# A change to a kernel

A Trainium2 kernel in raw Bass for eight cores. Each change is traced through the code before it is run; then its result is given, and at the end why.

## The inputs

From the reference program:

~~~python
kernel_name = 'mk_prb_d1_jaxref_1024_64761f'
def setup_inputs(seed: int = 0):
    np.random.seed(seed)
    _w = jnp.asarray
    def _L0_attn_setup():
        import jax, jax.numpy as jnp
        import numpy as np
        key = jax.random.key(seed)
        ks = jax.random.split(key, 5)
        B, T, D = (4, 4096, 1024)
        x = jax.random.normal(ks[0], (B, T, D), dtype=jnp.float32)
        Wqkv = jax.random.normal(ks[1], (D, 3 * D), dtype=jnp.float32) * D ** (-0.5)
        bqkv = jax.random.normal(ks[2], (3 * D,), dtype=jnp.float32) * 0.02
        Wout = jax.random.normal(ks[3], (D, D), dtype=jnp.float32) * D ** (-0.5)
        bout = jax.random.normal(ks[4], (D,), dtype=jnp.float32) * 0.02
        return {'x': x, 'Wqkv': Wqkv, 'bqkv': bqkv, 'Wout': Wout, 'bout': bout}
    _L0_attn_in = _L0_attn_setup()
    def _L0_ffn_setup():
        import jax, jax.numpy as jnp
        import numpy as np
        D_IN, D_HID = (1024, 4096)
        def _ternary(key, shape):
            return jax.random.randint(key, shape, -1, 2).astype(jnp.float32)
        def _tlin(x, w, s):
            return jnp.einsum('bsi,oi->bso', x, w) * s
        key = jax.random.key(seed)
        ks = jax.random.split(key, 12)
        inv = lambda fan: 1.0 / np.sqrt(fan).astype(np.float32)
        return {'x': jax.random.normal(ks[0], (4, 2048, D_IN), dtype=jnp.float32), 'w1_w': _ternary(ks[1], (D_HID, D_IN)), 'w1_s': jax.random.uniform(ks[2], (D_HID,), dtype=jnp.float32) * inv(D_IN), 'w2_w': _ternary(ks[3], (D_HID, D_IN)), 'w2_s': jax.random.uniform(ks[4], (D_HID,), dtype=jnp.float32) * inv(D_IN), 'h1_w': _ternary(ks[5], (D_HID, D_HID)), 'h1_s': jax.random.uniform(ks[6], (D_HID,), dtype=jnp.float32) * inv(D_HID), 'h2_w': _ternary(ks[7], (D_HID, D_HID)), 'h2_s': jax.random.uniform(ks[8], (D_HID,), dtype=jnp.float32) * inv(D_HID), 'w3_w': _ternary(ks[9], (D_IN, D_HID)), 'w3_s': jax.random.uniform(ks[10], (D_IN,), dtype=jnp.float32) * inv(D_HID)}
    _L0_ffn_in = _L0_ffn_setup()
    _d = {
        "L0_attn_x": _L0_attn_in["x"],
        "L0_attn_Wqkv": _L0_attn_in["Wqkv"],
        "L0_attn_bqkv": _L0_attn_in["bqkv"],
        "L0_attn_Wout": _L0_attn_in["Wout"],
        "L0_attn_bout": _L0_attn_in["bout"],
        "L0_ffn_w1_w": _L0_ffn_in["w1_w"],
        "L0_ffn_w1_s": _L0_ffn_in["w1_s"],
        "L0_ffn_w2_w": _L0_ffn_in["w2_w"],
        "L0_ffn_w2_s": _L0_ffn_in["w2_s"],
        "L0_ffn_h1_w": _L0_ffn_in["h1_w"],
        "L0_ffn_h1_s": _L0_ffn_in["h1_s"],
        "L0_ffn_h2_w": _L0_ffn_in["h2_w"],
        "L0_ffn_h2_s": _L0_ffn_in["h2_s"],
        "L0_ffn_w3_w": _L0_ffn_in["w3_w"],
        "L0_ffn_w3_s": _L0_ffn_in["w3_s"],
    }
    _x0 = _d["L0_attn_x"]
    _d["L0_attn_x"] = jax.random.normal(jax.random.fold_in(jax.random.key(seed), 1), (4, 4096, 1024), dtype=_x0.dtype)
    del _x0
    return _d
~~~

## The kernel

This version passes the check below. Parts that the changes do not touch are left out, as marked.

~~~python
import numpy as np
import ml_dtypes
import concourse.bass as bass
import concourse.mybir as mybir
from concourse.bass_utils import run_bass_kernel_spmd
from contextlib import ExitStack
F32 = mybir.dt.float32
BF16 = mybir.dt.bfloat16
F16 = mybir.dt.float16
AF = mybir.ActivationFunctionType
ALU = mybir.AluOpType
B, T, D, H = 4, 4096, 1024, 4096
NCORES = 8
TT = 1024
DC = D // 128
HC = H // 128
EPS = 1e-5
f32 = np.float32
NCH = 32
ROWLEN = 1028
# ... lines 21 to 27 stand in the diff
LAYER_GROUPS = [16, 16, 4]
LAYER_BASE = [0, 16, 32]
NG = 36
OPERAND = [
    {1: 0, 2: 2, 3: 5, 4: 6, 5: 1, 6: 3, 7: 4},
    {1: 7, 2: 9, 3: 10, 4: 3, 5: 8, 6: 0, 7: 1},
    {1: 2, 2: 4, 3: 6, 4: 0, 5: 5, 6: 7, 7: 8},
]
RESULT = [{11: 7, 12: 8, 21: 9, 22: 10}, {11: 2, 12: 5, 21: 4, 22: 6}]
NR = 9
WO_TILES = {u: [] for u in range(16)}
for n, u in enumerate([1, 2, 3, 4, 5, 5, 6, 7, 8, 8, 9, 10, 11, 11, 12, 13]):
    WO_TILES[u].append(n)
class Ring:
    def __init__(self):
        self.items = []
        self.at = {}
    def add(self, key):
        self.at[key] = len(self.items)
        self.items.append(key)
def ring_order():
    ring = Ring()
    for u in range(4):
        ring.add(("q", 0, u))
    for u in (3, 2, 1, 0):
        ring.add(("v", 0, u))
    ring.add(("bias", 0, 0))
    for t in range(2):
        for u in range(16):
            ring.add(("w1", t, u))
            ring.add(("w2", t, u))
            ring.add(("sw", t, u))
        for g in range(NG):
            for part in ("S1", "A11", "A21", "A22", "A12"):
                ring.add((part, t, g))
    return ring
def row_width(i):
    return (DC - i) * 128 + 1
def indent(i):
    return INDENT if row_width(i) % 512 == 1 else 0
def row_parts(i):
    ends = [e for e in range(512 - indent(i), row_width(i), 512)] + [row_width(i)]
    return list(zip([0] + ends, ends))
def psum_order():
    place, before, last = {}, {}, {}
    def use(key, *banks):
        place[key] = banks
        before[key] = []
        for b in banks:
            if last.get(b) is not None and last[b] not in before[key]:
                before[key].append(last[b])
# ... lines 79 to 95 stand in the diff
        use(("row", 0, i), *banks)
    use(("kv", 0, 0), 2, 3)
    n = 0
    for m, j in enumerate(KV_ORDER):
        for kind in ("Y", "Z") if j else ("Y",):
            use((kind, 0, j), *pair((0, 2, 3)[n % 3]))
            n += 1
    use(("chain", 0, 0), 0, 1)
    use(("chain", 0, 1), 2, 3)
    use(("second", 0, 0), 4, 5)
    use(("fifth", 0, 0), 6, 7)
    return place, before
def build_program():
    nc = bass.Bass("TRN2", target_bir_lowering=False, dynamic_dma_scratch_size=4096)
    x_hbm = nc.dram_tensor("x_fm", [D, T // 2], F32, kind="ExternalInput").ap()
    xt_hbm = nc.dram_tensor("x_tm", [T, D], F32, kind="ExternalInput").ap()
    bias_h = nc.dram_tensor("bias_kv", [128, 2048], F32, kind="ExternalInput").ap()
    wqkv = nc.dram_tensor("wqkv_t", [12, 128, 2048], F32, kind="ExternalInput").ap()
    wkt = nc.dram_tensor("wkt", [4, 128, 2052], F32, kind="ExternalInput").ap()
    wout = nc.dram_tensor("wout_t", [4, 128, 2048], F32, kind="ExternalInput").ap()
    w1 = nc.dram_tensor("w1_t", [16, 128, 2048], F32, kind="ExternalInput").ap()
    w2 = nc.dram_tensor("w2_t", [16, 128, 2048], F32, kind="ExternalInput").ap()
    h1 = nc.dram_tensor("h1_t", [64, 128, 2048], F32, kind="ExternalInput").ap()
    h2 = nc.dram_tensor("h2_t", [64, 128, 2048], F32, kind="ExternalInput").ap()
    w3 = nc.dram_tensor("w3_t", [16, 128, 2048], F32, kind="ExternalInput").ap()
    consts = nc.dram_tensor("consts", [128, 168], F32, kind="ExternalInput").ap()
    ones_h = nc.dram_tensor("ones_eye", [128, 384], F16, kind="ExternalInput").ap()
    out_h = nc.dram_tensor("out_fm", [D, T // 2], F32, kind="ExternalOutput").ap()
    part_h = nc.dram_tensor("part_fm", [D, T // 2], F32).ap()
    xn1_h = nc.dram_tensor("xn1", [128, DC * TT], F16).ap()
    RING = ring_order()
    PLACE, BEFORE = psum_order()
    with ExitStack() as ctx:
# ... lines 129 to 137 left out
        ps = en(nc.psum_tensor("ps", [128, 4096], F32))
        BK, BV, BO, S1C, S2C, H1C, H2C, S3C = 8, 16, 24, 32, 64, 96, 128, 160
        def block(b, lo=0, n=8192):
            return blk[:, b * 8192 + lo:b * 8192 + lo + n]
        def chunk(b, c, n=1):
            return block(b, c * 512, n * 512)
        def f32_at(b, lo, n):
            return block(b, lo // 2, 2 * n).bitcast(F32)
        def at(lo, n):
            return blk[:, lo:lo + n]
# ... lines 148 to 151 left out
        xs = [at(lo, 2048).bitcast(F32) for lo in (33024, 35072, 37120, 39168, 51456, 53504, 65552, 67600)]
        xT = [at(lo, 1024) for lo in (45856, 46880, 47904, 48928, 69648, 70672)]
# ... lines 154 to 161 left out
        mv, rstd, nmr, nsq, root = (small[:, lo:lo + n] for lo, n in ((0, 64), (64, 32), (96, 32), (128, 32), (160, 32)))
        bn = [small[:, 192 + 12 * j:204 + 12 * j] for j in range(2)]
        rsum, bias_sq = small[:, 216:217], small[:, 217:218]
        rsum_h = at(57088, 2)[:, 0:1]
        mrow = {}
        lo = 41216
        for i in range(DC):
            mrow[i] = at(lo, row_width(i))
            lo += row_width(i) + 1
        pbuf = [[at(lo + n * 1024, 1024) for n in range(2)] for lo in (45856, 47904, 52480)]
        qbuf = [block(7), block(8)]
        xn_buf = [block(9), block(10)]
        xo = [f32_at(10, j * 4096, TT) for j in range(4)]
        wo_sb = [block(3, u * 2048, 2048) for u in range(4)]
        temps = {"a": (ta[:, :], tb[:, :], tu[:, :]),
                 "b": tuple(at(51456 + j * 1024, 1024).bitcast(F32) for j in range(3))}
        x_sums = [block(4), block(10)]
        pt = [f32_at(1, j * 2048, 512) for j in range(8)]
        ot = [f32_at(3, j * 2048, 512) for j in range(8)]
        def sil(t, q):
            lo = 6144 + (11, 12, 21, 22).index(q) * 512
            return x_sums[t][:, lo:lo + 512]
        def x_part(c, h):
            return xn_buf[0].rearrange("p (c t) -> p c t", c=DC)[:, c:c + 4, h * 512:(h + 1) * 512]
        def x_sum(t, n):
            return x_sums[t][:, (n - 2) * 2048:(n - 1) * 2048].rearrange("p (c t) -> p c t", c=4)
        def rows(buf, c, n=TT):
            return buf[:, c * n:(c + 1) * n]
        def slot(pos, n=2048):
            return ring[:, (pos % NR) * 2048:(pos % NR) * 2048 + n]
# ... lines 192 to 203 stand in the diff
        s_x = [sem(f"s_x{j}") for j in range(NXS)]
# ... lines 205 to 211 stand in the diff
        s_xo = [sem(f"s_xo{j}") for j in range(4)]
        s_po = [sem(f"s_po{j}") for j in range(4)]
        s_save = sem("s_save")
        s_load = sem("s_load")
        s_pt = [sem(f"s_pt{j}") for j in range(8)]
        s_ot = [sem(f"s_ot{j}") for j in range(8)]
        s_nrm, s_wo, s_row, s_Y, s_Z, s_kv = sem("s_nrm"), sem("s_wo"), sem("s_row"), sem("s_Y"), sem("s_Z"), sem("s_kv")
        s_mm = {kind: sem("s_mm_" + kind) for kind in ("k", "q")}
        s_W = {k: sem(f"s_W{k}") for k in range(1, 8)}
        s_first, s_u2, s_U3 = sem("s_first"), sem("s_u2"), sem("s_U3")
        s_d = {q: sem(f"s_d{q}") for q in (11, 12, 22)}
        s_sil = {q: sem(f"s_sil{q}") for q in (11, 12, 21, 22)}
        s_h = {q: sem(f"s_h{q}") for q in (11, 12, 21, 22)}
        s_ws, s_xT, s_wot = sem("s_ws"), sem("s_xT"), sem("s_wot")
        s_P = {k: sem(f"s_P{k}") for k in range(1, 8)}
        s_take, s_sqq, s_xt, s_mrow = sem("s_take"), sem("s_sqq"), sem("s_xt"), sem("s_mrow")
        s_vln, s_rstd, s_kln, s_root = sem("s_vln"), sem("s_rstd"), sem("s_kln"), sem("s_root")
        s_qln, s_rq = sem("s_qln"), sem("s_rq")
        s_a = sem("s_a")
        s_g = {q: sem(f"s_g{q}") for q in (11, 12, 21, 22)}
        s_bn, s_ag, s_nmr, s_xr, s_kp = (sem(n) for n in ("s_bn", "s_ag", "s_nmr", "s_xr", "s_kp"))
        s_rs, s_rsh, s_py, s_pz, s_p = sem("s_rs"), sem("s_rsh"), sem("s_py"), sem("s_pz"), sem("s_p")
        s_fold = sem("s_fold")
        s_diag, s_kvc = sem("s_diag"), sem("s_kvc")
        s_qs, s_qk, s_add = sem("s_qs"), sem("s_qk"), sem("s_add")
        s_S = {n: sem(f"s_S{n}") for n in range(1, 5)}
        s_T = {n: sem(f"s_T{n}") for n in range(1, 5)}
        s_b, s_u3, s_c22, s_c21, s_c12 = sem("s_b"), sem("s_u3"), sem("s_c22"), sem("s_c21"), sem("s_c12")
        s_y = {q: sem(f"s_y{q}") for q in (11, 12, 21, 22)}
        def own_tile(g):
            return xn_buf[g // 8 % 2].rearrange("p (c t) -> p c t", c=DC)[:, :, g % 8 * 128:(g % 8 + 1) * 128]
        def group_of(t, layer, j):
            return t * NG + LAYER_BASE[layer] + j
        def where(G):
            t, g = divmod(G, NG)
            layer = 0 if g < 16 else 1 if g < 32 else 2
            return t, layer, g - LAYER_BASE[layer]
        def result_count(G):
            t, layer, j = where(G)
            return t * 32 + LAYER_BASE[layer] + j + 1
        def y_count(G):
            t, layer, j = where(G)
            return t * 4 + j + 1
        def t_count(t, layer, q):
            return t * 12 + layer * 4 + q + 1
# ... lines 257 to 263 stand in the diff
                return s_kq, n + 1
            if kind == "q":
                return s_take, i * DC + n + 1
            if kind == "qn":
                return s_qln, i + 1
            if kind == "row":
                return s_mrow, ROWS.index(n) + 1
            if kind == "Y" and n == 0:
                return s_p, KV_ORDER.index(0) + 1
            if kind in ("Y", "Z"):
                return s_py if kind == "Y" else s_pz, [j for j in KV_ORDER if j].index(n) + 1
            return s_diag, 1
        def unit_count(t, u):
            return t * 16 + u + 1
        def pair_count(w, t, u):
            return 2 * (t * 16 + u) + 1 + "ab".index(w)
        def sum_count(t, u, n):
            return 4 * (t * 16 + u) + n
        def ring_done(pos):
            kind, i, n = RING.items[pos]
            if kind == "q":
                return s_mm["q"], 2 * DC
            if kind == "bias":
                return s_B, DC + 1
            if kind == "v":
                return s_p, {3: 3, 2: 7}.get(n, len(KV_ORDER))
            if kind in ("w1", "w2", "sw"):
                return s_W[3], pair_count("a" if kind == "w1" else "b", i, n)
            if kind == "A11":
# ... lines 293 to 296 left out
        for pos, (kind, _, _) in enumerate(RING.items):
# ... lines 298 to 300 left out
        def landed(eng, key):
            pos = RING.at[key]
            eng.wait_ge(s_w[pos % NR], fills[pos])
            return slot(pos)
        def weight_source(kind, i, n):
# ... lines 306 to 311 left out
            quarter = ("A11", "A21", "A22", "A12").index(kind)
            layer, j = where(n)[1:]
            return (h1, h2, w3)[layer][j * 4 + quarter, :, :]
        def pool_program(po):
# ... lines 316 to 318 left out
            def load(key):
                pos = RING.at[key]
                po.dma_start(out=slot(pos), in_=weight_source(*key)).then_inc(s_w[pos % NR], 16)
            for pos, (kind, i, n) in enumerate(RING.items):
# ... lines 323 to 346 left out
        Y_AT = {key: n for n, key in enumerate(Y)}
# ... lines 348 to 386 left out
            def load_part(n):
                t, j, q = Y[n]
                r, col = y_place(t, j, q)
                sp.dma_start(out=pt[n % 8], in_=part_h[r, col]).then_inc(s_pt[n % 8], 16)
            for t in range(2):
                sp.wait_ge(s_P[7], group_of(t, 1, 15) + 1)
                if t == 0:
                    sp.wait_ge(s_P[2], group_of(0, 1, 15) + 1)
                    sp.dma_start(out=xn_buf[0], in_=xn1_h).then_inc(s_load, 16)
                for n in range(16 * t, 16 * t + 8):
                    load_part(n)
                for n in range(16 * t, 16 * t + 16):
                    _, j, q = Y[n]
                    r, col = y_place(t, j, q)
                    sp.wait_ge(s_y[q], t * 4 + j + 1)
                    if n == len(Y) - 1:
                        sp.dma_start(out=out_h[r, col.start:col.start + 256], in_=ot[n % 8][:, 0:256]
                                     ).then_inc(s_ot[n % 8], 16)
                        sp.wait_ge(s_y[q], t * 4 + j + 2)
                        sp.dma_start(out=out_h[r, col.start + 256:col.stop], in_=ot[n % 8][:, 256:512]
                                     ).then_inc(s_ot[n % 8], 16)
                        continue
                    sp.dma_start(out=out_h[r, col], in_=ot[n % 8]).then_inc(s_ot[n % 8], 16)
                    if n + 8 < 16 * t + 16:
                        load_part(n + 8)
            for j in range(8):
                sp.wait_ge(s_ot[j], 80 if j == (len(Y) - 1) % 8 else 64)
        def pe_program(pe):
            def room(key):
# ... lines 416 to 446 stand in the diff
                out = area(("T", 0, g)).bitcast(F16)
                for c in range(DC):
                    m = pe.transpose(out[:, c * 128:(c + 1) * 128], xt[g][:, c * 128:(c + 1) * 128], eye)
                m.then_inc(s_tp, 1)
            def key_form(g):
                pe.wait_ge(s_ev, g + 1)
                room(("U", 0, g))
                out = area(("U", 0, g))
                for i in range(DC):
                    if g == 0:
                        pe.wait_ge(*taken(("G", 0, i)))
                    if g < 16:
                        left = rows(xn_buf[g // 8], i)[:, g % 8 * 128:(g % 8 + 1) * 128]
                    else:
                        left = xT[g % NXT][:, i * 128:(i + 1) * 128]
                    for b in range(3):
                        lo, hi = max(i * 128, b * 512 - INDENT), min((b + 1) * 512 - INDENT, D + 1)
                        if lo < hi:
                            m = pe.matmul(out[:, INDENT + lo:INDENT + hi], left,
                                          mrow[i][:, lo - i * 128:hi - i * 128],
                                          start=(i == 0), stop=(i == (1, 5, DC - 1)[b]),
                                          skip_group_check=True)
                m.then_inc(s_mm["k"], 1)
            def query(s, oc):
                if s == 0 and oc == 0:
                    for u in range(4):
                        landed(pe, ("q", 0, u))
                room(("q", s, oc))
                for kc in range(DC):
                    w = slot(RING.at[("q", 0, kc // 2)])
                    lo = kc % 2 * 1024 + oc * 128
                    for h, out in enumerate(halves(("q", s, oc))):
                        m = pe.matmul(out, w[:, lo:lo + 128], rows(xn_buf[s], kc)[:, h * 512:(h + 1) * 512],
                                      start=(kc == 0), stop=(kc == DC - 1))
                m.then_inc(s_mm["q"], 1)
            def norm_pair(s, j):
# ... lines 483 to 486 left out
                for h, out in enumerate(halves(("qn", s, 0))):
                    m = pe.matmul(out, ones_b, sq[:, h * 512:(h + 1) * 512], start=(j == 0), stop=(j == 3))
                m.then_inc(s_nrm, 1)
            def gram_row(i):
                room(("row", 0, i))
                out = area(("row", 0, i))
                for g in range(NCH):
                    if i == ROWS[0]:
                        pe.wait_ge(s_xr, g + 1)
                    for lo, hi in row_parts(i):
                        m = pe.matmul(out[:, indent(i) + lo:indent(i) + hi], xt[g][:, i * 128:(i + 1) * 128],
                                      xt[g][:, i * 128 + lo:i * 128 + hi], start=(g == 0), stop=(g == NCH - 1))
                m.then_inc(s_row, 1)
            def bias_part():
                room(("kv", 0, 0))
                for i in range(DC + 1):
                    pe.wait_ge(s_B, i + 1)
                    if i < DC:
                        pe.wait_ge(s_mrow, ROWS.index(i) + 1)
# ... lines 506 to 509 left out
                    for h, out in enumerate(halves(("kv", 0, 0))):
# ... lines 511 to 513 left out
            def sums_of_column(j):
                for kind in ("Y", "Z") if j else ("Y",):
                    room((kind, 0, j))
                    parts = list(range(j + (kind == "Y")))
                    for i in parts:
                        pe.wait_ge(s_mrow, ROWS.index(i) + 1)
                        left = mrow[i][:, (j - i) * 128:(j - i + 1) * 128]
                        for h, out in enumerate(halves((kind, 0, j))):
                            if kind == "Y":
                                right = slot(RING.at[("v", 0, i // 2)])[:, i % 2 * 1024 + h * 512:i % 2 * 1024 + (h + 1) * 512]
# ... lines 524 to 528 left out
            def add_up(m):
                pe.wait_ge(s_p, m + 1)
                part = pbuf[m % 3][0]
                for h, out in enumerate(halves(("kv", 0, 0))):
# ... lines 533 to 535 left out
            def unit_product(w, k, t, u):
                n = "ab".index(w)
                xn = xn_buf[0]
                wt = slot(RING.at[("w1" if w == "a" else "w2", t, u)])
                sw = slot(RING.at[("sw", t, u)])
                out = ps[:, {2: 4, 5: 6, 3: 6}.get(k, 2 * (u % 2)) * 512 + n * 512:][:, 0:512]
                for c in range(4):
# ... lines 543 to 547 left out
                    right = {1: rows(xn, c)[:, 0:512], 2: rows(xn, 4 + c)[:, 0:512], 3: rows(xn, 4 + c)[:, 512:1024],
                             5: rows(xn, c)[:, 512:1024]}.get(k)
                    if right is None:
                        right = x_sums[t][:, {6: 0, 7: 1, 4: 2}[k] * 2048 + c * 512:][:, 0:512]
                    m = pe.matmul(out, left, right, start=(k in (1, 2, 5) and c == 0), stop=(c == 3),
                                  skip_group_check=k not in (1, 2, 5))
# ... lines 554 to 636 left out
            def attention_out(n, u):
                s, oc = divmod(n, DC)
                pe.wait_ge(s_wot, 64)
                w = wo_sb[oc // 2]
# ... lines 641 to 644 left out
                for kc in range(DC):
                    if oc == 0:
                        pe.wait_ge(s_qk, s * DC + kc + 1)
                    for h in range(2):
                        m = pe.matmul(ps[:, (4 + h) * 512:(5 + h) * 512],
                                      w[:, kc * 256 + oc % 2 * 128:kc * 256 + (oc % 2 + 1) * 128],
# ... lines 651 to 653 left out
            def product(k, G, w, first, part=range(16)):
                t, layer, j = where(G)
                for kc in part:
# ... lines 657 to 664 left out
                    m = pe.matmul(bank(k, G), w[:, kc * 128:(kc + 1) * 128], chunk(OPERAND[layer][k], kc),
                                  start=(first and kc == 0), stop=(kc == 15),
                                  skip_group_check=not first)
                if kc == 15:
                    m.then_inc(s_P[k], 1)
            def finish(G):
                t, _, g = G // NG, 0, G % NG
                pe.wait_ge(s_u3, G + 1)
                product(4, G, slot(RING.at[("A22", t, g)]), False)
                pe.wait_ge(s_c22, G + 1)
                pe.wait_ge(s_S[4], G + 1)
                if G == 2 * NG - 1:
                    w = slot(RING.at[("A12", t, g)])
                    for out, lo in zip(last_banks, (0, 256)):
                        for kc in range(16):
                            m = pe.matmul(out, w[:, kc * 128:(kc + 1) * 128],
                                          chunk(OPERAND[2][3], kc)[:, lo:lo + 256], start=(kc == 0), stop=(kc == 15))
                        m.then_inc(s_P[3], 1)
                    return
                product(3, G, slot(RING.at[("A12", t, g)]), False)
# ... lines 685 to 708 left out
                if j == 0:
                    second(G, range(0, 8))
                    if g == 0:
                        pe.wait_ge(s_sil[21], unit_count(t, 15))
                        pe.wait_ge(s_h[21], unit_count(t, 15))
                    fifth(G)
                    sixth(G, w)
                    second(G, range(8, 16))
                else:
                    fifth(G)
                    sixth(G, w)
                    second(G)
                seventh(G)
            def second(G, part=range(16)):
                t, g = divmod(G, NG)
                pe.wait_ge(s_a, G + 1)
                product(2, G, landed(pe, ("A12", t, g)), False, part)
            def fifth(G):
                t, g = divmod(G, NG)
                pe.wait_ge(s_S[1], G + 1)
                if g > 1:
                    pe.wait_ge(s_c12, G - 1)
                product(5, G, slot(RING.at[("S1", t, g)]), True)
            def sixth(G, w):
                pe.wait_ge(s_S[2], G + 1)
                if G % NG > 0:
                    pe.wait_ge(s_c21, G)
                product(6, G, w, True)
            def seventh(G):
                t, g = divmod(G, NG)
# ... lines 739 to 744 stand in the diff
                    transpose_chunk(g + 2)
                key_form(g)
            for s in range(2):
                for oc in range(DC):
                    query(s, oc)
                    if oc in (3, 5, 7):
                        norm_pair(s, oc // 2 - 1)
                    if (s, oc) == (1, 0):
                        norm_pair(0, 3)
            for n, i in enumerate(ROWS):
                gram_row(i)
                if n == 0:
                    norm_pair(1, 3)
            for v in range(4):
                landed(pe, ("v", 0, v))
            bias_part()
            for m, j in enumerate(KV_ORDER):
                sums_of_column(j)
                if m > 1:
                    add_up(m - 2)
            add_up(len(KV_ORDER) - 2)
            for t in range(2):
                hidden1(t)
                for g in range(NG):
                    group(t * NG + g)
                finish(t * NG + NG - 1)
        def act_program(ac):
            def inverse_deviation(m):
                r = rstd[:, 2 * m:2 * m + 2]
                ac.wait_ge(s_ag, 2 * m + 2)
                ac.activation(r, mv[:, 4 * m + 1:4 * m + 4:2], AF.Ln, bias=f32(EPS)).then_inc(s_vln, 1)
                ac.wait_ge(s_vln, m + 1)
                ac.activation(r, r, AF.Exp, scale=f32(-0.5)).then_inc(s_rstd, 1)
            def normalise(g):
                ac.wait_ge(s_nmr, g // 2 + 1)
                ac.activation(xt[g][:, 0:D], xs[g % NXS], AF.Identity, bias=nmr[:, g:g + 1],
# ... lines 781 to 787 stand in the diff
            def take_chunk(g):
                ac.wait_ge(s_tp, g + 1)
                src = area(("T", 0, g)).bitcast(F16).rearrange("p (c t) -> p c t", c=DC)
                if g < 16:
                    dst = own_tile(g)
                else:
                    dst = xT[g % NXT].rearrange("p (c t) -> p c t", c=DC)
                    if g >= 16 + NXT:
                        ac.wait_ge(s_mm["k"], g - NXT + 1)
                ac.activation(dst, src, AF.Identity).then_inc(s_ev, 1)
            def key_roots():
                ac.wait_ge(s_kq, NCH)
                ac.wait_ge(s_bb, 1)
                ac.activation(root, nsq, AF.Ln, bias=bias_sq).then_inc(s_kln, 1)
                ac.wait_ge(s_kln, 1)
                ac.activation(root, root, AF.Exp, scale=f32(-0.25)).then_inc(s_root, 1)
            def query_norm(s):
                ac.wait_ge(s_nrm, s * 4 + 4)
                if s:
                    ac.wait_ge(s_qs, s * DC)
                ac.activation(rq_b, area(("qn", s, 0)), AF.Ln).then_inc(s_qln, 1)
                ac.wait_ge(s_qln, s + 1)
                ac.activation(rq_b, rq_b, AF.Exp, scale=f32(-0.5)).then_inc(s_rq, 1)
            def take_q(s, oc):
                n = s * DC + oc
                J = n // 2
                dst = rows(qbuf[s], oc)
                ac.wait_ge(s_mm["q"], n + 1)
                ac.activation(dst, area(("q", s, oc)), AF.Identity, bias=cst[:, oc:oc + 1]).then_inc(s_take, 1)
                if oc % 2:
# ... lines 818 to 822 left out
                ac.activation(kp_odd if oc % 2 else kp[J % 3], dst, AF.Square).then_inc(s_sqq, 1)
            def take_row(i):
                ac.wait_ge(s_row, ROWS.index(i) + 1)
                ac.activation(mrow[i], area(("row", 0, i))[:, indent(i):indent(i) + row_width(i)], AF.Identity,
                              scale=MSCALE).then_inc(s_mrow, 1)
            def chain(w, t, u):
                n = 2 * (u % 2) + "ab".index(w)
                return ps[:, n * 512:(n + 1) * 512]
# ... lines 831 to 845 left out
            def silu(q, t, u):
                src = {11: temps["a"][0], 12: temps["a"][1], 22: temps["a"][2]}.get(q)
                if q == 21:
                    ac.wait_ge(s_W[4], pair_count("a", t, u))
                    src = chain("a", t, u)
# ... lines 851 to 857 left out
                ac.activation(sil(t, q), src, AF.Silu, scale=cst[:, col:col + 1]).then_inc(s_sil[q], 1)
# ... lines 859 to 880 left out
            def results(G, q, src, after):
                t, layer, j = where(G)
                if layer == 2:
                    return
                n = j if q in (11, 12) else j + 16
                col = (H1C, H2C)[layer] + n
                ac.wait_ge(*after)
                if G == 0 and q == 22:
                    for r in range(4):
                        ac.wait_ge(s_po[r], 64)
                ac.activation(chunk(RESULT[layer][q], j), src, AF.Gelu,
                              scale=cst[:, col:col + 1]).then_inc(s_g[q], 1)
            def rest(G):
                results(G, 22, tu[:, :], (s_c22, G + 1))
                results(G, 21, ta[:, :], (s_c21, G + 1))
            def group(G):
                t, layer, j = where(G)
                g = G % NG
                if g > 0:
                    rest(G - 1)
                if g > 0:
                    ac.wait_ge(s_P[1], G + 1)
                    if where(G - 1)[1] < 2:
                        ac.wait_ge(s_g[21], result_count(G - 1))
                    else:
                        ac.wait_ge(s_y[21], y_count(G - 1))
                    ac.activation(ta[:, :], bank(1, G), AF.Identity).then_inc(s_a, 1)
                    results(G - 1, 12, tb[:, :], (s_c12, G))
                results(G, 11, bank(1, G), (s_P[2], G + 1))
# ... lines 910 to 916 stand in the diff
            normalise(2)
            take_chunk(1)
            for g in range(NCH):
                if g + 3 < NCH:
                    normalise(g + 3)
                if g % 2 == 0 and g // 2 + 2 < NCH // 2:
                    inverse_deviation(g // 2 + 2)
                if g + 2 < NCH:
                    take_chunk(g + 2)
            key_roots()
            ac.wait_ge(s_ini, 16)
            for s in range(2):
                for oc in range(DC):
                    take_q(s, oc)
                    if (s, oc) == (1, 1):
                        query_norm(0)
            for n, i in enumerate(ROWS):
                take_row(i)
                if n == 0:
                    query_norm(1)
            for t in range(2):
                gate(t)
                for g in range(NG):
                    group(t * NG + g)
        def dve_program(ve):
            def measure(g):
                ve.wait_ge(s_x[g % NXS], 16 * (g // NXS + 1))
                if g >= 2:
                    ve.wait_ge(s_ag, g - 1)
                for h in range(2):
                    ve.bn_stats(bn[g % 2][:, 6 * h:6 * h + 6], xs[g % NXS][:, h * 512:(h + 1) * 512]).then_inc(s_bn, 1)
            def aggregate(g):
                ve.wait_ge(s_bn, 2 * g + 2)
                ve.bn_aggr(mv[:, 2 * g:2 * g + 2], bn[g % 2]).then_inc(s_ag, 1)
            def shift(m):
                ve.wait_ge(s_rstd, m + 1)
                ve.scalar_tensor_tensor(nmr[:, 2 * m:2 * m + 2], mv[:, 4 * m:4 * m + 4:2], -1.0, rstd[:, 2 * m:2 * m + 2],
# ... lines 954 to 960 stand in the diff
            def square_sum(g):
                ve.wait_ge(s_mm["k"], g + 1)
                if g == 0:
                    ve.wait_ge(s_fill, 1)
                if g:
                    ve.wait_ge(s_kq, g)
                ve.scalar_tensor_tensor(unread, area(("U", 0, g))[:, INDENT:INDENT + D + 1], 1.0, xt[g][:, 0:D + 1],
                                        ALU.mult, ALU.mult, accum_out=nsq[:, g:g + 1]).then_inc(s_kq, 1)
            def bias_square():
                ve.wait_ge(s_kq, NCH)
                b = landed(ve, ("bias", 0, 0))[:, 0:1024]
                ve.scalar_tensor_tensor(unread[:, 0:1024], b, 1.0, b, ALU.mult, ALU.mult,
                                        accum_out=bias_sq).then_inc(s_bb, 1)
            def scale_chunk(g):
                ve.wait_ge(s_root, 1)
                ve.tensor_scalar(xt[g], xt[g], root[:, g:g + 1], None, ALU.mult).then_inc(s_xr, 1)
            def norm_pair(s, j):
                J = s * 4 + j
                ve.wait_ge(s_sqq, 2 * J + 2)
                ve.tensor_tensor(kp[J % 3], kp[J % 3], kp_odd, ALU.add).then_inc(s_kp, 1)
            def scale_by_norm(s, oc):
                ve.wait_ge(s_rq, s + 1)
                ve.tensor_mul(rows(qbuf[s], oc), rows(qbuf[s], oc), rq_b).then_inc(s_qs, 1)
            def sum_of_roots():
                ve.wait_ge(s_root, 1)
                ve.scalar_tensor_tensor(nsq, root, MSCALE, root, ALU.mult, ALU.mult, accum_out=rsum).then_inc(s_rs, 1)
                ve.wait_ge(s_rs, 1)
                ve.tensor_copy(rsum_h, rsum).then_inc(s_rsh, 1)
            def mix_weights(i):
# ... lines 990 to 1002 left out
                ve.tensor_tensor(mixed[i], slot(RING.at[("v", 0, i // 2)])[:, i % 2 * 1024:(i % 2 + 1) * 1024], bk,
# ... lines 1004 to 1007 left out
            def column_products(m):
# ... lines 1009 to 1011 left out
                left, right = wk[j], slot(RING.at[("v", 0, j // 2)])[:, j % 2 * 1024:(j % 2 + 1) * 1024]
                y, z = area(("Y", 0, j)), area(("Z", 0, j)) if j else None
# ... lines 1014 to 1021 left out
                n = [i for i in KV_ORDER if i].index(j)
# ... lines 1023 to 1028 left out
            def extract_kv():
                ve.wait_ge(s_kv, len(KV_ORDER))
                ve.wait_ge(s_qs, 2 * DC)
                ve.scalar_tensor_tensor(rq_b.rearrange("p (c t) -> p c t", c=DC),
                                        area(("kv", 0, 0)).rearrange("p (c t) -> p c t", c=DC), 1.0 / MSCALE,
# ... lines 1034 to 1038 left out
            def scale_by_kv(s, oc):
                ve.wait_ge(s_kvc, 1)
                ve.tensor_scalar(rows(qbuf[s], oc), rows(qbuf[s], oc), kv_acc[:, oc:oc + 1], None,
# ... lines 1042 to 1061 left out
            def weight_sum(t, u, n):
                return slot(RING.at[("sw", t, u)])[:, (n - 1) * 1024:n * 1024].rearrange("p (k c o) -> p k c o", k=2, c=4)
# ... lines 1064 to 1089 left out
            def add_temp(w, q, t, u):
                j, k, bank_of = {11: (0, 2, 4), 12: (1, 3, 6), 22: (2, 5, 6)}[q]
                n = bank_of + "ab".index(w)
# ... lines 1093 to 1096 left out
                ve.tensor_tensor(tmp, ps[:, n * 512:(n + 1) * 512], tmp, ALU.add).then_inc(s_d[q], 1)
            def gate_quarter(q, t, u):
                if q == 21:
                    n = 2 * (u % 2) + 1
                    src = ps[:, n * 512:(n + 1) * 512]
                    ve.wait_ge(s_W[4], pair_count("b", t, u))
                else:
                    src = temps["b"][(11, 12, 22).index(q)]
# ... lines 1105 to 1108 left out
                ve.scalar_tensor_tensor(chunk(dst, u), src, cst[:, col:col + 1], sil(t, q),
# ... lines 1110 to 1113 left out
            def gate(t):
                for u in range(17):
# ... lines 1116 to 1135 left out
                    if u < 16:
                        add_temp("a", 11, t, u)
                        add_temp("b", 11, t, u)
                        if t == 0 and u == 0:
                            input_sum(0, 4)
                            extract_kv()
                            for oc in range(DC):
                                scale_by_kv(0, oc)
# ... lines 1144 to 1149 left out
                    if t == 0 and u == 1:
                        for oc in range(DC):
                            scale_by_kv(1, oc)
# ... lines 1153 to 1157 left out
            def second_sum(G):
                t, g = divmod(G, NG)
                s1, a11 = slot(RING.at[("S1", t, g)]), slot(RING.at[("A11", t, g)])
# ... lines 1161 to 1163 left out
            def attention_out(n):
# ... lines 1165 to 1167 left out
                ve.scalar_tensor_tensor(xo[n % 4], ps[:, 2048:3072], cst[:, BO + c:BO + c + 1],
# ... lines 1169 to 1216 left out
            def last_output(G):
# ... lines 1218 to 1222 left out
                for i, (src, half) in enumerate(zip(last_banks, (slice(0, 256), slice(256, 512)))):
                    ve.wait_ge(s_P[3], G + 1 + i)
                    ve.scalar_tensor_tensor(ot[n % 8][:, half], src, scale, tb[:, half],
                                            ALU.mult, ALU.add).then_inc(s_y[12], 1)
            def early_sums(G):
# ... lines 1228 to 1232 left out
                s1 = slot(at["S1"])
# ... lines 1234 to 1237 left out
            def group(G):
# ... lines 1239 to 1245 left out
                a11 = slot(RING.at[("A11", t, g)])
# ... lines 1247 to 1266 left out
                ve.tensor_tensor(tb[:, :], bank(6, G), ta[:, :], ALU.add).then_inc(s_b, 1)
                if j == 0:
                    if layer == 0:
                        t_sum(3, t, layer, 3)
                    if layer > 0:
                        ve.wait_ge(s_P[6], G)
                        ve.wait_ge(s_g[21], result_count(G - 1))
                    for q in range(2):
                        t_sum(4, t, layer, q)
                a12 = landed(ve, ("A12", t, g))
                ve.wait_ge(s_P[2], G + 1)
                ve.wait_ge(s_S[2], G + 1)
                ve.tensor_tensor(a12, a12, a11, ALU.subtract).then_inc(s_S[4], 1)
                output(G, 11, bank(1, G), (s_P[2], G + 1))
                if j == 0:
                    for q in range(2, 4):
                        t_sum(4, t, layer, q)
                if layer < 2 and j % 4 == 0 and j > 0:
                    ve.wait_ge(s_g[11], result_count(G - 1))
                    ve.wait_ge(s_g[12], result_count(G - 1))
                    t_sum(1, t, layer + 1, j // 4 - 1)
                if t == 0 and g in (NG - 3, NG - 2):
                    ve.wait_ge(s_load, 16)
                    ve.wait_ge(s_P[3], group_of(0, 1, 15) + 1)
                    for n in (1, 2) if g == NG - 3 else (3, 4):
                        input_sum(1, n)
                if g == NG - 1:
                    rest_22(G)
                    if t == 1:
# ... lines 1296 to 1305 stand in the diff
            aggregate(2)
            aggregate(3)
            take_form(3)
            shift(1)
# ... lines 1310 to 1317 stand in the diff
                if g + 6 < NCH:
                    measure(g + 6)
                if g % 2 == 0 and g // 2 + 2 < NCH // 2:
                    shift(g // 2 + 2)
                square_sum(g)
                if g + 6 < NCH:
                    aggregate(g + 6)
            bias_square()
            for j in range(8):
                for g in range(4 * j, 4 * j + 4):
                    scale_chunk(g)
                norm_pair(*divmod(j, 4))
                if j >= 6:
                    for oc in range(4 * j - 24, 4 * j - 20):
                        scale_by_norm(0, oc)
            sum_of_roots()
            for oc in range(DC):
                scale_by_norm(1, oc)
            for i in range(DC + 1):
                mix_weights(i)
            input_sum(0, 1)
            unit_sums(0, 0)
            for m in range(len(KV_ORDER)):
                column_products(m)
            ve.wait_ge(s_ini, 16)
            input_sum(0, 2)
            input_sum(0, 3)
            for t in range(2):
                gate(t)
# ... lines 1347 to 1405 left out
    for core in range(NCORES):
# ... lines 1407 to 1411 left out
    for core in range(NCORES):
# ... lines 1413 to 1416 left out
~~~

## The check

Each version is built for the chip and then run in the instruction-level simulator with its race detector on. The run must end, and the outputs must be finite and agree with the reference within bounds. A version can fail by a data race, a semaphore race, a deadlock, NaN or inf, wrong values, a read of memory that it has not written, or a refusal by the build. The simulator fills memory that was never written with NaN and refuses most reads of bytes that still belong to an earlier tile.

## Change 1, to the kernel above

~~~diff
--- before.py
+++ after.py
@@ -21,7 +21,10 @@
 NXS = 8
 NXT = 6
 MSCALE = 0.0625
-FORMS = [0, 1, 2, 5, 3, 4, 6, 7]
+FORMS = [1, 0, 6, 7, 2, 5, 3, 4]
+FORMS_ACT, FORMS_DVE = [1, 0, 6, 7], [2, 5, 3, 4]
+FORM_AT = {6: 1, 7: 258, 4: 256}
+WARM = 36
 ROWS = [1, 0, 2, 3, 4, 5, 6, 7]
 INDENT = 256
 KV_ORDER = [6, 0, 7, 1, 5, 2, 4, 3]
@@ -79,17 +82,17 @@
             last[b] = key
     def pair(n):
         return 2 * n, 2 * n + 1
-    for i, banks in zip(FORMS, ((0, 1, 2), (3, 4), (5, 6), (7,), (0, 1), (3, 4), (2,), (5,))):
+    for i, banks in zip(FORMS, ((3, 4), (0, 1, 2), (2,), (2,), (5, 6), (7,), (3, 4), (0, 1))):
         use(("G", 0, i), *banks)
     for g in range(2):
         use(("T", 0, g), 7 - g % 2)
     for g in range(NCH):
         if g + 2 < NCH:
             use(("T", 0, g + 2), 7 - g % 2)
-        use(("U", 0, g), *range(3 * (g % 2), 3 * (g % 2) + 3))
+        use(("U", 0, g), *range(3 - 3 * (g % 2), 6 - 3 * (g % 2)))
     for s in range(2):
         for oc in range(DC):
-            use(("q", s, oc), *pair(oc % 3))
+            use(("q", s, oc), *pair(oc % 3 if s else (2, 0, 1, 2, 0, 1, 2, 1)[oc]))
             if (s, oc) in ((0, 3), (1, 3)):
                 use(("qn", s, 0), 6, 7)
     for i, banks in zip(ROWS, ((0, 1), (2, 3, 4), (6, 7), (0, 1), (2, 3), (5,), (4,), (6,))):
@@ -192,12 +195,15 @@
         def area(key):
             banks = PLACE[key]
             return ps[:, banks[0] * 512:(banks[-1] + 1) * 512]
+        def form_area(i):
+            return area(("G", 0, i))[:, FORM_AT.get(i, 0):]
         def halves(key):
             return [ps[:, b * 512:(b + 1) * 512] for b in PLACE[key]]
         def bank(k, G):
             n = {1: 0, 2: 0, 6: 1, 7: 1, 4: 1}.get(k, 2 + G % 2)
             return ps[:, n * 512:(n + 1) * 512]
         last_banks = [ps[:, b * 512:b * 512 + 256] for b in (4, 5)]
+        idle = slot(8, 512)
         def sem(name):
             return en(nc.semaphore(name))
         s_ini, s_one = sem("s_ini"), sem("s_one")
@@ -205,7 +211,7 @@
         s_kt = [sem(f"s_kt{u}") for u in range(4)]
         s_wk = sem("s_wk")
         s_tp, s_G, s_ev, s_U, s_kq, s_bb = sem("s_tp"), sem("s_G"), sem("s_ev"), sem("s_U"), sem("s_kq"), sem("s_bb")
-        s_form = sem("s_form")
+        s_form, s_idle = sem("s_form"), sem("s_idle")
         s_Bk, s_Bv, s_B, s_kb = sem("s_Bk"), sem("s_Bv"), sem("s_B"), sem("s_kb")
         s_fill = sem("s_fill")
         s_w = [sem(f"s_w{j}") for j in range(NR)]
@@ -257,7 +263,7 @@
         def taken(key):
             kind, i, n = key
             if kind == "G":
-                return (s_U, n + 1) if n < 3 else (s_form, FORMS.index(n) - 2)
+                return (s_U, FORMS_ACT.index(n) + 1) if n in FORMS_ACT else (s_form, FORMS_DVE.index(n) + 1)
             if kind == "T":
                 return s_ev, n + 1
             if kind == "U":
@@ -416,31 +422,31 @@
                 for old in BEFORE[key]:
                     pe.wait_ge(*taken(old))
             def gram_step(i, e):
-                out, width = area(("G", 0, i)), row_width(i)
+                out, width, at_col = form_area(i), row_width(i), FORM_AT.get(i, 0)
                 w = kt[e // 2][:, e % 2 * 1026:e % 2 * 1026 + 1025]
-                for lo in range(0, width, 512):
-                    hi = min(lo + 512, width)
+                ends = [end for end in range(512 - at_col, width, 512)] + [width]
+                for lo, hi in zip([0] + ends, ends):
                     m = pe.matmul(out[:, lo:hi], w[:, i * 128:(i + 1) * 128], w[:, i * 128 + lo:i * 128 + hi],
-                                  start=(e == 0), stop=(e == DC - 1))
-                if e == DC - 1:
-                    m.then_inc(s_G, 1)
+                                  start=(e == 0 and i not in (6, 7)), stop=(e == DC - 1),
+                                  skip_group_check=(i in (0, 6, 7)))
+                if e == DC - 1 and i not in (0, 6):
+                    m.then_inc(s_G, 3 if i == 7 else 1)
             def weights_gram():
                 for u in range(4):
                     pe.wait_ge(s_kt[u], 16)
                     if u < 3:
                         for e in (2 * u, 2 * u + 1):
-                            for i in FORMS[0:4]:
+                            for i in FORMS[0:6]:
                                 gram_step(i, e)
-                for i in FORMS[0:4]:
+                for i in FORMS[0:6]:
                     gram_step(i, 6)
                     gram_step(i, 7)
                 pe.wait_ge(s_one, 16)
-                for n, i in enumerate(FORMS[4:8]):
+                for n, i in enumerate(FORMS[6:8]):
                     room(("G", 0, i))
                     for e in range(DC):
                         gram_step(i, e)
-                    if n < 2:
-                        transpose_chunk(n)
+                    transpose_chunk(n)
             def transpose_chunk(g):
                 pe.wait_ge(s_xt, g + 1)
                 room(("T", 0, g))
@@ -739,6 +745,9 @@
                 pe.wait_ge(s_b, G + 1)
                 pe.wait_ge(s_S[3], G + 1)
                 product(7, G, landed(pe, ("A21", t, g)), False)
+            pe.wait_ge(s_idle, 1)
+            for n in range(WARM):
+                pe.matmul(ps[:, 3584:4096], idle[:, 0:128], idle, start=True, stop=True)
             weights_gram()
             for g in range(NCH):
                 if g + 2 < NCH:
@@ -781,7 +790,7 @@
                               scale=rstd[:, g:g + 1]).then_inc(s_xt, 1)
             def take_form(i):
                 ac.wait_ge(s_G, FORMS.index(i) + 1)
-                src = area(("G", 0, i))
+                src = form_area(i)
                 ac.activation(mrow[i][:, 0:128], src[:, 0:128], AF.Identity)
                 ac.activation(mrow[i][:, 128:row_width(i)], src[:, 128:row_width(i)], AF.Identity,
                               scale=f32(2.0)).then_inc(s_U, 1)
@@ -910,7 +919,7 @@
             inverse_deviation(0)
             normalise(0)
             normalise(1)
-            for i in range(3):
+            for i in FORMS_ACT:
                 take_form(i)
             take_chunk(0)
             inverse_deviation(1)
@@ -954,7 +963,7 @@
                                         ALU.mult, ALU.mult).then_inc(s_nmr, 1)
             def take_form(i):
                 ve.wait_ge(s_G, FORMS.index(i) + 1)
-                src = area(("G", 0, i))
+                src = form_area(i)
                 ve.tensor_copy(mrow[i][:, 0:128], src[:, 0:128])
                 ve.tensor_scalar(mrow[i][:, 128:row_width(i)], src[:, 128:row_width(i)], 2.0, None,
                                  ALU.mult).then_inc(s_form, 1)
@@ -1296,10 +1305,12 @@
                         fold_12(G)
                     rest_21_12(G)
             bias = slot(RING.at[("bias", 0, 0)])
+            ve.memset(idle, 0.0).then_inc(s_idle, 1)
             for g in range(2):
                 measure(g)
                 aggregate(g)
             shift(0)
+            take_form(2)
             take_form(5)
             measure(2)
             measure(3)
@@ -1310,8 +1321,6 @@
             measure(4)
             aggregate(4)
             take_form(4)
-            take_form(6)
-            take_form(7)
             measure(5)
             aggregate(5)
             for g in range(NCH):
~~~

### Trace

**Step 1. Hunks in order.**
- Constants: `FORMS` is reordered. `FORMS_ACT`, `FORMS_DVE`, `FORM_AT` and `WARM = 36` are new.
- `psum_order`: new banks for G, for U (first group 3..5, then 0..2), and for the first eight q keys.
- Helpers: `form_area`, and `idle = slot(8, 512)` in the ring.
- Semaphores: `s_idle` is new.
- `taken`: G keys use `s_U` for ACT forms and `s_form` for DVE forms.
- `gram_step`, `weights_gram`: column offsets, start flags, a `s_G` step of 3, six forms in the first phase and two in the second.
- PE: 36 warm matmuls into columns 3584:4096, which is bank 7.
- ACT and DVE: `take_form` reads `form_area`. ACT takes 1, 0, 6, 7; DVE takes 2, 5, 3, 4. DVE first does a memset of `idle`.

**Step 2. Do the shared banks fit?**
Widths `(DC - i) * 128 + 1` are 1025, 897, 769, 641, 513, 385, 257, 129 for i = 0..7. Row 0 in banks 0..2 uses only column 0 of bank 2. Row 6 at offset 1 uses columns 1..257 of bank 2, and row 7 at 258 uses 258..386. These are disjoint and below 512. Row 4 at 256 over banks 0,1 has ends [256, 513]: pieces at columns 256..511 and 512..768, neither crossing a bank. Row 6 evaluates `range(511, 257, 512)`, which is empty, so one piece; row 7 likewise. Row 0 gives ends 512, 1024, 1025. All bank limits hold.

**Step 3. Do rows 6 and 7 accumulate on garbage?**
They never set `start`. At e=0 the loop order is 1, 0, 6, 7, 2, 5. Row 0's piece (1024, 1025) has `start=True` in bank 2. The Trainium skill's PSUM page says such a matmul clears the bits of the whole 2 KiB bank over the written quadrants, and all 128 output partitions are written here. Row 6 then finds clear bits and overwrites; row 7 the same. From e=1 all three columns sets have their bits set and add. No later start touches bank 2 before the forms are taken. `skip_group_check` covers 0, 6 and 7. The sums are right.

**Step 4. `s_G` counts.**
In the last phase each row does e=6 and e=7. Row 1 gives 1. Rows 0 and 6 give nothing. Row 7 gives +3, total 4. Row 2 gives 5, row 5 gives 6, row 3 gives 7, row 4 gives 8. The waits `FORMS.index(i) + 1` are 1:1, 0:2, 6:3, 7:4, 2:5, 5:6, 3:7, 4:8. Rows 0, 6 and 7 are released together at 4, after the last write to bank 2, so ACT never reads bank 2 while PE writes it. Matmuls complete in program order, so row 7's increment covers rows 0 and 6. All increments come from PE.

Is a step of 3 legal on a compute instruction? The overview says compute semaphores increment by 1, while DMAs use 16. No printed line has another compute step above 1, and no printed line shows the builder refusing one. This is a residual risk for H.

**Step 5. Bank reuse after the first phase.**
G3 on (3,4): `BEFORE` is [G1], `taken` is `s_U >= 1`. T0 on bank 7: before [G5], `s_form >= 2`, since DVE takes 2 then 5. G4 on (0,1): before [G0], `s_U >= 2`. T1 on bank 6: before [G2], `s_form >= 1`. U0 on 3,4,5: before [G3, G2], `s_form >= 3` and 1. U1 on 0,1,2: before [G4, G7], `s_form >= 4` and `s_U >= 4`; G0 and G6 precede G7 on the same ACT queue. The six first-phase forms call no `room`, and among them only 0, 6, 7 share a bank, on the one PE queue. Bank ownership is closed by these waits.

**Step 6. Deadlock over the new order?**
PE: forms, G3 (needs ACT's first take), transpose 0 (`s_xt >= 1`, `s_form >= 2`), G4, transpose 1. ACT: `normalise(0)`, `normalise(1)`, forms 1, 0, 6, 7, `take_chunk(0)`, `inverse_deviation(1)`, `normalise(2)`. DVE: measures and aggregates 0, 1, `shift(0)`, forms 2, 5, measures and aggregates 2, 3, form 3, `shift(1)`, form 4. ACT's `normalise(0)` needs `shift(0)`, which precedes the DVE forms. DVE form 2 needs `s_G` 5, which has no wait on forms. Form 3 needs `s_G` 7, hence ACT's form 1. `shift(1)` needs `s_rstd` 2, so ACT must pass `take_chunk(0)`, which needs transpose 0 and thus form 5, already done. Form 4 needs G4, which needs `s_U` 2. No cycle appears. The memset is first on DVE and waits for nothing, so the warm-up starts.

**Step 7. Query banks.**
For s=0 the pairs are 2,0,1,2,0,1,2,1. q(0,0) on 4,5 follows U30 (even g, banks 3..5). q(0,1) on 0,1 follows U31. q(0,2) on 2,3 follows U31 and U30. q(0,7) on 2,3 follows q(0,5), so it waits `s_take` 6. For s=1, oc=0 on 0,1 follows q(0,4), and oc=1 on 2,3 follows q(0,7). Banks 6,7 stay with `qn`. Readers use `area(("q", s, oc))`, so they follow the table, and later keys draw `BEFORE` from the same `last`.

**Step 8. `mrow` from other engines.**
Rows 6 and 7 move from DVE to ACT, row 2 from ACT to DVE. `key_form(0)` waits for `taken(("G", 0, i))` for every i, using the new lists: row 6 needs `s_U` 3, row 7 `s_U` 4, row 4 `s_form` 4. The rows span 41216 to 45840, clear of `xs` (the lower four buffers ending at 41216, the others from 51456) and `xT` (from 45856). Rows 6 and 7 are now written while PE still reads `kt` for later forms; `kt`'s placement is left out, but earlier code already wrote rows 3, 4 and 6 during such reads, leaving only row 7's 129 columns new. Any left-out wait on `s_U` or the old fifth `s_form` count cannot be seen.

**Step 9. Who else writes `idle`?**
Ring positions 0..3 are q, 4..7 are v, 8 is ("bias", 0, 0), so slot 8 with `NR = 9` is the bias slot. DVE memsets its first 512 columns and PE reads them 36 times. The pool's bias DMA also writes them: `po.dma_start(out=slot(pos), ...)`. Position 8 is the slot's first fill, so the ring itself supplies no earlier occupant to wait for. If the pool issued it with no wait, the memset, the warm reads and the DMA would be unordered, a race.

The pool loop's body, lines 323 to 346, is left out and unchanged, so any wait there on a PE, ACT or DVE event decides this. Bias is first needed in `bias_square`, after `s_kq` reaches 32, so a delayed load is plausible. A wait on anything after the warm-up, such as a transpose count, would order both the memset and the reads. The suspicion stays open.

**Step 10. The warm matmuls.**
`pe.wait_ge(s_idle, 1)` follows the memset, so the bytes are written. Operands are a 128-column stationary and 512 moving columns, one bank of fp32 output. Bank 7 is next used by row 5 with `start=True` at e=0, which clears and overwrites on the same PE queue. No engine reads bank 7 before `s_G` 6.

**Step 11. Weighing.**
Banks, flags, counts and ordering all agree on the printed lines. The riskiest new access is `idle` in the bias slot: `s_idle` orders memset against PE, but the line ordering the bias DMA after them is unseen. If it is missing, B comes first. The step of 3 is the lesser risk, for H. A pass is forecast, with B as the main alternative.

Verdict before the run: it passes the check (chance of passing: 69 in 100).

### Result

The version passed the check.

## Why change 1 passed

A near version failed with a data race:

~~~text
PsumBankConflict: PSUM bank conflict (core 0): Activation READ(ps) and the earlier DVE READ(ps) both use PSUM bank 2, partitions 0-31, and nothing orders them: the earlier instruction is DVE instruction #9 and engine Activation is only synchronized with DVE instructions through #8.
Prior Instruction I-14851 : DVE TensorCopy out=[dt.float16@blk_set+45452:[[90112, 128], [1, 128]]] in=[dt.float32@ps_set+1025:[[4096, 128], [1, 128]]] 
Current Instruction I-19186 : ACT Activation out=[dt.float16@blk_set+41344:[[90112, 128], [1, 897]]] in=[dt.float32@ps_set+128:[[4096, 128], [1, 897]], 0, 2, 0] func=ActivationFunctionType.Identity  update:S[s_U]++1
~~~

From that version to this one:

~~~diff
--- before.py
+++ after.py
@@ -23,5 +23,5 @@
 MSCALE = 0.0625
 FORMS = [1, 0, 6, 7, 2, 5, 3, 4]
-FORMS_ACT, FORMS_DVE = [1, 0, 2], [6, 7, 5, 3, 4]
+FORMS_ACT, FORMS_DVE = [1, 0, 6, 7], [2, 5, 3, 4]
 FORM_AT = {6: 1, 7: 258, 4: 256}
 WARM = 36
@@ -1311,6 +1311,5 @@
                 aggregate(g)
             shift(0)
-            take_form(6)
-            take_form(7)
+            take_form(2)
             take_form(5)
             measure(2)
~~~

Bank 2 is where this could most easily have broken. Column 1024 of row 0 opens it, row 6 sits at column 1 and row 7 at column 258 (`FORM_AT = {6: 1, 7: 258, 4: 256}`). Three forms therefore share one physical bank, and whichever engines read them must not overlap.

The line `FORMS_ACT, FORMS_DVE = [1, 0, 6, 7], [2, 5, 3, 4]`, with DVE's matching `take_form(2)` call, keeps this right: every reader of the forms in bank 2 is on the ACT queue, and DVE's form 2 reads banks 5 and 6. The rise `3 if i == 7 else 1` releases rows 0, 6 and 7 only after PE's last write of these forms to that bank.

The near version had `[1, 0, 2], [6, 7, 5, 3, 4]` and `take_form(6)` on DVE. Its message shows DVE's TensorCopy of 128 columns at `ps_set+1025`, which is row 6 at column 1 of bank 2, against ACT's 897-column read from `ps_set+128`. That is row 0's second activation, covering columns 128 to 1024, and its last column is in bank 2. Two reads suffice: the Trainium skill's PSUM page counts reads against reads by two engines on one bank and quadrant as a collision. The message states the same rule.

On a chip. No chip run of this version is shown, and a pass in the simulator leaves that open.

The trace in hindsight. The forecast was right. Steps 2 to 5 decided it, and Step 5's remark that G0 and G6 precede G7 on the same ACT queue names the protection. Step 4 looked only at PE against ACT; a DVE reader of bank 2, the near version's fault, was never posed as a question, though its assignment of forms closes it. Step 5's "Bank ownership is closed by these waits" holds on recount.

Step 8's row range, the `s_G` thresholds and the bank pieces all recount. Step 9 rested on the left-out pool loop; the pass settles that doubt for the checker, as it does Step 4's doubt about a rise of 3 being refused. The passing version has neither fault in the check.

To carry over. When a change packs several PSUM results into one bank, list which engine reads each of them, counting a single spilled column, and check that readers of that bank are on one engine or ordered, even when all only read.
